# A change to a kernel

A Trainium2 kernel in Tile. Each change is traced through the code before it is run; then its result is given, and at the end why.

## The inputs

From the reference program:

~~~python
kernel_name = 'mk_conv_preact_d2_conv_nchw512_769f76'
~~~

The reference program's inputs, by name, type and shape:

~~~text
x: float32 [2, 512, 64, 64]
L0_conv_dw_w: float32 [512, 1, 3, 3]
L0_conv_dw_b: float32 [512]
L0_conv_ln_g: float32 [512]
L0_conv_ln_b: float32 [512]
L0_conv_off_w: float32 [512, 288]
L0_conv_off_b: float32 [288]
L0_conv_mask_w: float32 [512, 144]
L0_conv_mask_b: float32 [144]
L0_conv_in_w: float32 [512, 512]
L0_conv_in_b: float32 [512]
L0_conv_out_w: float32 [512, 512]
L0_conv_out_b: float32 [512]
L1_conv_Wq: float32 [64, 512]
L1_conv_Wk: float32 [64, 512]
L1_conv_Wv: float32 [512, 512]
L1_conv_align_w: float32 [64]
L1_conv_Wfc: float32 [512, 512]
L1_conv_bfc: float32 [512]
L1_conv_gamma: float32 [512]
L1_conv_beta: float32 [512]
~~~

## The kernel

This version passes the check below. Parts that the changes do not touch are left out, as marked.

~~~python
from collections import deque
from contextlib import ExitStack
import concourse.bass as bass
import concourse.tile as tile
from concourse import mybir
from concourse.masks import make_identity
from concourse._compat import with_exitstack
F32 = mybir.dt.float32
I32 = mybir.dt.int32
AF = mybir.ActivationFunctionType
ALU = mybir.AluOpType
AX = mybir.AxisListType
PSUM = bass.MemoryType.PSUM
DRAM = bass.MemoryType.DRAM
P = 128
NB = 2
C = 512
KB = C // P
H = W = 64
S = H * W
WP = W + 2
NPOS = WP * WP
XPL = 4420
G = 16
CG = C // G
NP = 9
GP = G * NP
CH = 512
NCH = S // CH
ROWS = CH // W
NT = S // P
NQ = NPOS // P
QLAST = NQ * P
CORNERS = (0, 1, WP, WP + 1)
DQ = 64
RND = 12582912.0
EPS = 1e-5
@with_exitstack
def general_path(ctx: ExitStack, tc: tile.TileContext, t_in: dict, out: bass.AP):
# ... lines 40 to 42 left out
    const = ctx.enter_context(tc.tile_pool(name="const", bufs=1))
    dram = ctx.enter_context(tc.tile_pool(name="dram", bufs=1, space=DRAM))
    tables = [dram.tile([NPOS * G, 4 * CG], F32, name=f"table{n}") for n in range(NB)]
    x1_d = [dram.tile([NCH, P, KB, CH], F32, name=f"x1_{n}") for n in range(NB)]
    c0_d = dram.tile([NCH, P, KB, CH], F32, name="c0")
    def load(name, shape, src=None, pool=const):
        t = pool.tile(shape, F32, name=f"{name}_sb")
        nc.sync.dma_start(t, t_in[name] if src is None else src)
        return t
    def load_w(name, cols, pool):
        return load(name, [P, KB, cols], t_in[name].rearrange("(kb p) m -> p kb m", p=P), pool)
    gmat = load("gmat", [P, P])
    ident = const.tile([P, P], F32, name="ident")
    make_identity(nc, ident)
    eps = const.tile([P, 1], F32, name="eps")
    nc.vector.memset(eps, EPS)
    stats2 = [const.tile([P, KB, NCH, 6], F32, name=f"stats2_{n}") for n in range(NB)]
    def group_norm(mv, k, small, psum):
        p1 = psum.tile([P, CH], F32, tag="st", name="gn_p1")
        nc.tensor.matmul(p1[:, : 2 * k], gmat, mv.rearrange("p k s -> p (k s)"), start=True, stop=True)
        gm = small.tile([P, k, 2], F32, name=f"gn_gm{k}")
        nc.vector.tensor_copy(gm.rearrange("p k s -> p (k s)"), p1[:, : 2 * k])
        d = small.tile([P, k], F32, name=f"gn_d{k}")
        nc.vector.tensor_sub(d, mv[:, :, 0], gm[:, :, 0])
        nc.vector.tensor_mul(d, d, d)
        p2 = psum.tile([P, CH], F32, tag="st", name="gn_p2")
        nc.tensor.matmul(p2[:, :k], gmat, d, start=True, stop=True)
        var = small.tile([P, k], F32, name=f"gn_var{k}")
        nc.vector.tensor_add(var, gm[:, :, 1], p2[:, :k])
        nc.scalar.activation(var, var, AF.Sqrt, bias=eps)
        sc = small.tile([P, k], F32, name=f"gn_sc{k}")
        nc.vector.reciprocal(sc, var)
        bi = small.tile([P, k], F32, name=f"gn_bi{k}")
        nc.vector.scalar_tensor_tensor(bi, gm[:, :, 0], -1.0, sc, ALU.mult, ALU.mult)
        return sc, bi
    with ExitStack() as l0:
        wp = l0.enter_context(tc.tile_pool(name="l0w", bufs=1))
        big = l0.enter_context(tc.tile_pool(name="l0big", bufs=4))
        cv = l0.enter_context(tc.tile_pool(name="l0conv", bufs=2))
        gp = l0.enter_context(tc.tile_pool(name="l0gather", bufs=4))
        sm = l0.enter_context(tc.tile_pool(name="l0small", bufs=2))
        ps = l0.enter_context(tc.tile_pool(name="l0ps", bufs=2, space=PSUM))
        xp = wp.tile([P, KB, XPL], F32, name="xp")
        for kb in range(KB):
# ... lines 87 to 90 left out
        in_w = load_w("L0_conv_in_w", C, wp)
# ... lines 92 to 104 left out
        ones = wp.tile([P, P], F32, name="ones_c")
        nc.vector.memset(ones, 1.0 / C)
        def build_table(n):
            for kb in range(KB):
                raw = []
                st = sm.tile([P, 8, 6], F32, name="gn_st")
                for h in range(2):
                    t = big.tile([P, S // 2], F32, tag="big", name="xraw")
# ... lines 113 to 116 left out
                mv = sm.tile([P, 1, 2], F32, name="gn_mv")
# ... lines 118 to 128 left out
            if QLAST < NPOS:
                z = sm.tile([(NPOS - QLAST) * G, 4 * CG], F32, name="zeros")
                nc.vector.memset(z, 0.0)
                nc.sync.dma_start(rows[QLAST * G :, :], z)
            for k in range(NQ):
                quad = big.tile([P, G, 4, CG], F32, tag="big", name="quad")
                for j, d in enumerate(CORNERS):
                    pq = ps.tile([P, C], F32, tag="mm", bufs=4, name="pq")
# ... lines 137 to 152 left out
        def features(n, ch):
            a = cv.tile([P, KB, CH], F32, tag="conv", name="conv")
# ... lines 155 to 166 left out
            def mean_over_c(src):
                p = ps.tile([P, CH], F32, tag="st", name="p_mean")
                for kb in range(KB):
                    nc.tensor.matmul(p, ones, src[:, kb, :], start=(kb == 0), stop=(kb == KB - 1))
                return p
            mu = mean_over_c(a)
            nc.vector.tensor_sub(a, a, mu.unsqueeze(1).to_broadcast([P, KB, CH]))
            f = cv.tile([P, KB, CH], F32, tag="feat", name="feat")
# ... lines 175 to 177 left out
            rstd = sm.tile([P, CH], F32, name="rstd", bufs=1)
# ... lines 179 to 190 left out
        def sampling(n, t):
            f = feats[n, t // 4]
            cols = slice((t % 4) * P, (t % 4 + 1) * P)
            po = ps.tile([P, C], F32, tag="mm", bufs=4, name="po")
# ... lines 195 to 198 left out
            xy = sm.tile([P, 2 * GP], F32, name="xy")
# ... lines 200 to 203 left out
            m = sm.tile([P, G, NP], F32, name="m")
# ... lines 205 to 207 left out
            r = sm.tile([P, 2 * GP], F32, name="r")
# ... lines 209 to 211 left out
            pos = sm.tile([P, GP], F32, name="pos", bufs=1)
            nc.vector.scalar_tensor_tensor(pos, r[:, GP:], float(WP), r[:, :GP], ALU.mult, ALU.add)
            idx = sm.tile([P, GP], I32, name="idx")
            nc.vector.scalar_tensor_tensor(idx, pos, float(G), gidx, ALU.mult, ALU.add)
            yield
            sx = sm.tile([P, G], F32, name="sx")
# ... lines 218 to 224 left out
            wt = sm.tile([P, GP, 4], F32, name="wt")
            lo = sm.tile([P, GP], F32, name="lo", bufs=1)
            hi = sm.tile([P, GP], F32, name="hi", bufs=1)
# ... lines 228 to 235 left out
        urgent, lazy = deque(), deque()
        def step(queue):
            while queue:
                try:
                    next(queue[0])
                    return
                except StopIteration:
                    queue.popleft()
        def drain(queue):
            while queue:
                step(queue)
# ... lines 247 to 250 left out
        for n in range(NB):
            for t in range(NT):
                ch, sub = divmod(t, 4)
                if sub == 0:
                    res = big.tile([P, KB, CH], F32, tag="big", name="res")
                    nc.sync.dma_start(res, x_v[n, :, :, ch * CH : (ch + 1) * CH])
                    dT = big.tile([P, KB, CH], F32, tag="big", name="dT")
# ... lines 258 to 265 left out
                acc = sm.tile([P, G, CG], F32, name="acc")
                for g in range(G):
                    v = gp.tile([P, NP, 4 * CG], F32, name="v")
# ... lines 269 to 282 left out
                pt = ps.tile([P, KB, P], F32, tag="tr", name="p_tr")
# ... lines 284 to 286 left out
                if sub == 3:
                    for cb in range(KB):
                        py = ps.tile([P, C], F32, tag="mm", bufs=4, name="py")
# ... lines 290 to 304 left out
    with ExitStack() as l1:
        xc = l1.enter_context(tc.tile_pool(name="xc", bufs=10))
        bnp = l1.enter_context(tc.tile_pool(name="bnp", bufs=1))
        gamma = load("L1_conv_gamma", [P, KB], None, bnp)
        beta = load("L1_conv_beta", [P, KB], None, bnp)
        bst = bnp.tile([P, KB, NB * NCH, 6], F32, name="bst")
        last = []
        with ExitStack() as at:
            aw = at.enter_context(tc.tile_pool(name="l1w", bufs=1))
            kv = at.enter_context(tc.tile_pool(name="l1kv", bufs=1))
            wk2 = at.enter_context(tc.tile_pool(name="l1work", bufs=2))
            ps = at.enter_context(tc.tile_pool(name="l1ps", bufs=2, space=PSUM))
# ... lines 317 to 321 left out
            ones = aw.tile([P, P], F32, name="ones_k")
            nc.vector.memset(ones, 1.0)
            nmz = aw.tile([P, 4, DQ + 1], F32, name="nmz")
            nc.vector.memset(nmz, 0.0)
            wv = xc.tile([P, KB, C], F32, tag="xc", name="wv")
            nc.sync.dma_start(wv, t_in["L1_conv_Wv"].rearrange("(kb p) m -> p kb m", p=P))
            wc = aw.tile([P, KB, C], F32, name="wc")
            for cb in range(KB):
                pw = ps.tile([P, C], F32, tag="mm", name="pw")
# ... lines 331 to 336 left out
            for n in range(NB):
                mv = wk2.tile([P, KB, 2], F32, name="mv2")
# ... lines 339 to 341 left out
                kT = kv.tile([DQ + 1, S], F32, name="kT")
                nc.vector.memset(kT[DQ : DQ + 1, :], 1.0)
                vt = kv.tile([P, S // P, C], F32, name="vt")
                xs = []
                for ch in range(NCH):
                    xt = xc.tile([P, KB, CH], F32, tag="xc", name="xt")
# ... lines 348 to 354 left out
                    pk = ps.tile([P, CH], F32, tag="mm", name="pk")
# ... lines 356 to 360 left out
                    for sub in range(4):
                        pv = ps.tile([P, C], F32, tag="av", bufs=4, name="pv")
# ... lines 363 to 368 left out
                def queries(qb):
                    pq = ps.tile([P, CH], F32, tag="mm", name="pq")
# ... lines 371 to 374 left out
                    q = wk2.tile([DQ + 1, CH], F32, name="q")
                    nc.scalar.activation(q[:DQ, :], pq[:DQ, :], AF.Tanh)
                    nc.vector.tensor_scalar(q[:DQ, :], q[:DQ, :], al, None, ALU.mult)
                    mx = wk2.tile([P, 4, NCH], F32, name="mx")
                    for qi in range(4):
                        for j in range(NCH):
                            pm = ps.tile([P, CH], F32, tag="mm", name="pm")
# ... lines 382 to 387 left out
                    pn = ps.tile([P, CH], F32, tag="mm", name="pn")
# ... lines 389 to 393 left out
                for qb in range(NCH):
                    qn = queries(qb + 1) if qb + 1 < NCH else None
                    av = [ps.tile([P, CH], F32, tag="av", bufs=4, name=f"av{cb}") for cb in range(KB)]
                    tot = wk2.tile([P, CH], F32, name="tot", bufs=1)
                    def probs(kt):
                        pS = ps.tile([P, CH], F32, tag="st", name="pS")
                        nc.tensor.matmul(pS, kT[:, kt * P : (kt + 1) * P], q, start=True, stop=True)
                        e = wk2.tile([P, CH], F32, name="e", bufs=3)
                        nc.scalar.activation(e, pS, AF.Exp)
                        if kt == 0:
                            nc.vector.tensor_copy(tot, e)
                        else:
                            nc.vector.tensor_add(tot, tot, e)
                        return e
# ... lines 408 to 416 left out
                    pr = ps.tile([P, CH], F32, tag="mm", name="pr")
                    nc.tensor.matmul(pr, ones, tot, start=True, stop=True)
                    rin = wk2.tile([P, CH], F32, name="rin", bufs=1)
                    nc.vector.reciprocal(rin, pr)
                    ct = xc.tile([P, KB, CH], F32, tag="xc", name="ct")
                    for cb in range(KB):
                        nc.vector.tensor_mul(ct[:, cb, :], av[cb], rin)
                        pf = ps.tile([P, CH], F32, tag="mm", name="pf")
# ... lines 425 to 438 left out
        fin = l1.enter_context(tc.tile_pool(name="fin", bufs=4))
        bmv = bnp.tile([P, KB, 2], F32, name="bmv")
        for kb in range(KB):
            nc.vector.bn_aggr(bmv[:, kb, :], bst[:, kb, :, :].rearrange("p a b -> p (a b)"))
        bsc = bnp.tile([P, KB], F32, name="bsc")
# ... lines 444 to 446 left out
        bsh = bnp.tile([P, KB], F32, name="bsh")
        nc.vector.tensor_mul(bsh, bmv[:, :, 0], bsc)
        nc.vector.tensor_sub(bsh, beta, bsh)
        for n in reversed(range(NB)):
            for ch in range(NCH):
                xr = fin.tile([P, KB, CH], F32, name="xr")
                nc.sync.dma_start(xr, x1_d[n][ch])
                if n + 1 < NB:
                    ct = fin.tile([P, KB, CH], F32, name="cr")
# ... lines 456 to 465 left out
WIN = W + 4
PR, PC = 4, 8
SY, SX = PR + 4, PC + 4
SN = SY * SX
PX = W // PC
SEL0 = (PR - 1) * SX + PC - 1
NW = 25
NSEQ = NB * NCH
SUM_MAX = 1e20
SCORE_MAX = 40.0
@with_exitstack
def kernel_body(ctx: ExitStack, tc: tile.TileContext, t_in: dict, out: bass.AP):
    nc = tc.nc
    keep = ctx.enter_context(tc.tile_pool(name="keep", bufs=1))
    far = keep.tile([P, NSEQ], F32, name="far")
    sums = keep.tile([P, 2, 4 * G], F32, name="sums")
    nc.vector.memset(sums, 0.0)
    al = keep.tile([DQ, 2], F32, name="al_f")
# ... lines 484 to 487 left out
    with tc.tile_pool(name="flag", bufs=1) as fp, tc.tile_pool(name="flagps", bufs=1, space=PSUM) as fps:
        ident = fp.tile([P, P], F32, name="ident_f")
        make_identity(nc, ident)
        om1 = fp.tile([P, 1], F32, name="om1")
        nc.vector.tensor_reduce(om1, far, AX.X, ALU.max)
        nc.vector.tensor_scalar(om1, om1, 0.0, 2.0, ALU.is_gt, ALU.mult)
        sm1 = fp.tile([P, 1], F32, name="sm1")
# ... lines 495 to 497 left out
        pt = fps.tile([1, P], F32, name="pt_f")
        nc.tensor.transpose(pt, om1, ident)
        om2 = fp.tile([1, 1], F32, name="om2")
        nc.vector.tensor_reduce(om2, pt, AX.X, ALU.max)
        pa = fps.tile([1, 1], F32, name="pa_f")
        nc.tensor.matmul(pa, al[:, 1:2], al[:, 0:1], start=True, stop=True)
        nc.vector.tensor_max(om2, om2, pa)
        beyond = keep.tile([1, 1], I32, name="beyond")
# ... lines 506 to 511 left out
def window_path(ctx: ExitStack, tc: tile.TileContext, t_in: dict, out: bass.AP, far: bass.AP, sums: bass.AP):
# ... lines 513 to 515 left out
    const = ctx.enter_context(tc.tile_pool(name="wconst", bufs=1))
    dram = ctx.enter_context(tc.tile_pool(name="wdram", bufs=1, space=DRAM))
    x1_d = [dram.tile([NCH, P, KB, CH], F32, name=f"wx1_{n}") for n in range(NB)]
    c0_d = dram.tile([NCH, P, KB, CH], F32, name="wc0")
    wc_d = dram.tile([P, KB, C], F32, name="wvfc")
    v_d = [[dram.tile([P, 7, C // 2], F32, name=f"wv{n}_{k}") for k in range(S // P // 2)] for n in range(NB)]
    def load(name, shape, src=None, pool=const, **kw):
        t = pool.tile(shape, F32, name=f"{name}_sb", **kw)
        nc.sync.dma_start(t, t_in[name] if src is None else src)
        return t
    def load_w(name, cols, pool, **kw):
        return load(name, [P, KB, cols], t_in[name].rearrange("(kb p) m -> p kb m", p=P), pool, **kw)
    gmat = load("gmat", [P, P])
    ident = const.tile([P, P], F32, name="ident")
    make_identity(nc, ident)
    eps = const.tile([P, 1], F32, name="eps")
    nc.vector.memset(eps, EPS)
    stats2 = [const.tile([P, KB, NCH, 6], F32, name=f"stats2_{n}") for n in range(NB)]
    def group_norm_steps(mv, k, small, psum, result):
        p1 = psum.tile([P, CH], F32, tag="mm", name="gn_p1")
        nc.tensor.matmul(p1[:, : 2 * k], gmat, mv.rearrange("p k s -> p (k s)"), start=True, stop=True)
        yield
        gm = small.tile([P, k, 2], F32, name=f"gn_gm{k}")
        nc.vector.tensor_copy(gm.rearrange("p k s -> p (k s)"), p1[:, : 2 * k])
        d = small.tile([P, k], F32, name=f"gn_d{k}")
        nc.vector.tensor_sub(d, mv[:, :, 0], gm[:, :, 0])
        nc.vector.tensor_mul(d, d, d)
        yield
        p2 = psum.tile([P, CH], F32, tag="mm", name="gn_p2")
        nc.tensor.matmul(p2[:, :k], gmat, d, start=True, stop=True)
        yield
        var = small.tile([P, k], F32, name=f"gn_var{k}")
        nc.vector.tensor_add(var, gm[:, :, 1], p2[:, :k])
        nc.scalar.activation(var, var, AF.Sqrt, bias=eps)
        yield
        sc = small.tile([P, k], F32, name=f"gn_sc{k}")
        nc.vector.reciprocal(sc, var)
        bi = small.tile([P, k], F32, name=f"gn_bi{k}")
        nc.vector.scalar_tensor_tensor(bi, gm[:, :, 0], -1.0, sc, ALU.mult, ALU.mult)
        result += [sc, bi]
    def group_norm(mv, k, small, psum):
        result = []
        for _ in group_norm_steps(mv, k, small, psum, result):
            pass
        return result
    with ExitStack() as l0:
        wp = l0.enter_context(tc.tile_pool(name="w0w", bufs=1))
        io = l0.enter_context(tc.tile_pool(name="w0io", bufs=1))
        cv = l0.enter_context(tc.tile_pool(name="w0conv", bufs=1))
        sm = l0.enter_context(tc.tile_pool(name="w0small", bufs=1))
        ps = l0.enter_context(tc.tile_pool(name="w0ps", bufs=4, space=PSUM))
        xt_d = [dram.tile([WIN, WIN, C], F32, name=f"xt_{n}") for n in range(NB)]
        xn = wp.tile([P, KB, ROWS + 2, W], F32, name="xn")
        bt = wp.tile([P, G, 2 * PX, PR * PC], F32, name="bt")
        awT = wp.tile([P, G, P], F32, name="awT")
        img = [bt.rearrange("p g q d -> p (g q d)")[:, h * S : (h + 1) * S] for h in range(2)]
        img += [
            io.tile([P, PX, C], F32, tag="patch", name=f"img{h}", bufs=2).rearrange("p q c -> p (q c)") for h in range(2)
        ]
        for kb in range(KB):
            for h in range(2):
                eng = nc.sync if h else nc.scalar
                eng.dma_start(img[kb][:, h * (S // 2) : (h + 1) * (S // 2)], x_v[0, :, kb, h * (S // 2) : (h + 1) * (S // 2)])
        in_w = load_w("L0_conv_in_w", C, wp)
        in_b = load("L0_conv_in_b", [P, KB], t_in["L0_conv_in_b"].rearrange("(kb p) -> p kb", p=P), wp)
        dw_w = load("L0_conv_dw_w", [P, KB, 9], None, wp)
        dw_b = load("L0_conv_dw_b", [P, KB], None, wp)
        ln_g = load("L0_conv_ln_g", [P, KB], None, wp)
        ln_b = load("L0_conv_ln_b", [P, KB], None, wp)
        om_w = wp.tile([P, KB, 3, NP, G], F32, name="om_w_pg")
        om_b = wp.tile([P, 3, NP, G], F32, name="om_b_pg")
        om_w0 = cv.tile([P, KB, 3 * GP], F32, tag="feat", name="om_w_sb")
        nc.sync.dma_start(om_w0, t_in["om_w"].rearrange("(kb p) m -> p kb m", p=P))
        om_b0 = cv.tile([P, 3 * GP], F32, tag="dT", name="om_b_sb", bufs=2)
        nc.sync.dma_start(om_b0, t_in["om_b"].partition_broadcast(P))
        for kb in range(KB):
# ... lines 592 to 595 left out
        ones = wp.tile([P, P], F32, name="ones_c")
        nc.vector.memset(ones, 1.0 / C)
        id32 = wp.tile([P, 32], F32, name="id32")
# ... lines 599 to 601 left out
        sel = wp.tile([P, SEL0 + SN], F32, name="sel")
# ... lines 603 to 607 left out
        edge = io.tile([P, C], F32, tag="res", name="edge", bufs=4)
# ... lines 609 to 615 left out
        def image_stats(n):
            mv = sm.tile([P, KB, 2], F32, name="gn_mv")
            size = CH if n == 0 else CH // 2
            pieces, ahead = deque((kb, h) for kb in range(KB) for h in range(S // size)), deque()
            for kb in range(KB):
                st = sm.tile([P, 16, 6], F32, name="gn_st")
                for h in range(S // size):
                    if n == 0:
                        t = img[kb][:, h * size : (h + 1) * size]
                    else:
                        while len(ahead) < 3 and pieces:
                            k2, h2 = pieces.popleft()
                            ahead.append(io.tile([P, size], F32, name="xraw", bufs=3))
# ... lines 629 to 637 left out
            gn[n] = [sm.tile([P, KB], F32, name=f"gn_{k}{n}") for k in ("scale", "bias")]
            nc.vector.tensor_copy(gn[n][0], sc)
            nc.vector.tensor_copy(gn[n][1], bi)
        def project(i):
# ... lines 642 to 646 left out
            def read(kb):
                if i == 0:
                    raws.append(img[kb][:, lo * W : hi * W].rearrange("p (r c) -> p r c", c=W))
                else:
                    t = io.tile([P, ROWS + 2, W], F32, name="raw", bufs=3)
                    nc.sync.dma_start(t[:, : hi - lo, :].rearrange("p r c -> p (r c)"), x_v[n, :, kb, lo * W : hi * W])
                    raws.append(t[:, : hi - lo, :])
# ... lines 654 to 668 left out
            for t in range(ROWS // 2):
                pq = ps.tile([P, C], F32, tag="mm", name="pq")
# ... lines 671 to 676 left out
                xj = io.tile([P, C], F32, name="xj", bufs=2)
# ... lines 678 to 682 left out
        def features(i):
            a = cv.tile([P, KB, CH], F32, tag="conv", name="conv")
            def tap_of(kb, tap):
                dy, dx = tap // 3, tap % 3 - 1
                acc = a[:, kb, :].rearrange("p (r c) -> p r c", c=W)
                src = xn[:, kb, dy : dy + ROWS, max(dx, 0) : W + min(dx, 0)]
                return acc[:, :, max(-dx, 0) : W + min(-dx, 0)], src, dw_w[:, kb, tap : tap + 1]
# ... lines 690 to 693 left out
            for kb in range(KB):
# ... lines 695 to 699 left out
                if kb == 1:
                    tot = sm.tile([P, CH], F32, tag="tot", name="tot")
# ... lines 702 to 705 left out
            def mean_over_c(tot):
                p = ps.tile([P, CH], F32, tag="mm", name="p_mean")
                nc.tensor.matmul(p, ones, tot, start=True, stop=True)
                return p
# ... lines 710 to 712 left out
            f = cv.tile([P, KB, CH], F32, tag="feat", name="feat")
            for kb in range(KB):
                nc.scalar.activation(f[:, kb, :], a[:, kb, :], AF.Square)
                if kb == 1:
                    sq = sm.tile([P, CH], F32, tag="tot", name="sq")
# ... lines 718 to 722 left out
            rstd = sm.tile([P, CH], F32, tag="tot", name="rstd")
# ... lines 724 to 736 left out
        def weights(i):
            f = feats.pop(i)
            o = sm.tile([P, 3, NP, 4 * G], F32, name="o")
            aw = sm.tile([P, 5, 5, 4 * G], F32, name="aw")
            nc.gpsimd.memset(aw.rearrange("p y x q -> p (y x q)"), 0.0)
            for t in range(4):
                po = ps.tile([P, CH], F32, tag="mm", name="po")
# ... lines 744 to 757 left out
            tx = sm.tile([P, 2, 3, NP, 4 * G], F32, tag="tx", name="tx")
# ... lines 759 to 767 left out
            sx = sm.tile([P, 4 * G], F32, name="sx")
            nc.vector.tensor_reduce(sx, m.rearrange("p k q -> p q k"), AX.X, ALU.add)
            rs = sm.tile([P, 4 * G], F32, name="rs")
# ... lines 771 to 775 left out
            my = sm.tile([P, 3, NP, 4 * G], F32, name="my")
# ... lines 777 to 780 left out
            for k in (4, 0, 1, 2, 3, 5, 6, 7, 8):
                kx, ky = divmod(k, 3)
                dst = aw[:, ky : ky + 3, kx : kx + 3, :]
                pk = dst if k == 4 else sm.tile([P, 3, 3, 4 * G], F32, tag="pk", name="pk")
# ... lines 785 to 791 left out
            at = sm.tile([P, G, 4, 32], F32, tag="tx", name="at")
# ... lines 793 to 796 left out
            for b in range(4):
                pt = ps.tile([P, 4, P], F32, tag="mm", name="p_tr")
# ... lines 799 to 803 left out
        def fetch(i, s):
            if i >= NSEQ:
                return
            n, ch = divmod(i, NCH)
            t = io.tile([P, PX, C], F32, name="patch", bufs=2)
            for p in range(PX):
                nc.sync.dma_start(
                    t[:SN, p, :], xt_d[n][ch * ROWS + PR * s : ch * ROWS + PR * s + SY, PC * p : PC * p + SX, :]
                )
            patches[i, s] = t
        def sample(i):
            n, ch = divmod(i, NCH)
            at = [awT[32 * t : 32 * t + NW].rearrange("w g (c s r p) -> w c r g s p", c=2, s=2, r=PR) for t in range(4)]
            for d0 in range(0, PR * PC, 4):
                pb = ps.tile([P, 4, 2 * PX * G], F32, tag="big", bufs=2, name="pb")
# ... lines 819 to 828 left out
            def read(cb):
                res[cb] = io.tile([P, CH], F32, name="res", bufs=4)
                nc.sync.dma_start(res[cb], x_v[n, :, cb, ch * CH : (ch + 1) * CH])
            dT = cv.tile([P, KB, CH], F32, tag="dT", name="dT", bufs=2)
            for s in range(2):
                xp = patches.pop((i, s))
                for cb in range(KB):
                    pa = ps.tile([P, PX, 4, PR * PC], F32, tag="big", bufs=2, name="pa")
# ... lines 837 to 853 left out
            for cb in range(KB):
                py = ps.tile([P, CH], F32, tag="mm", name="py")
# ... lines 856 to 865 left out
        def run(*generators):
            for gen in generators:
                for _ in gen:
                    pass
        class Chain:
            def __init__(self, stage, i):
                self.steps = stage(i) if 0 <= i < NSEQ else iter(())
            def __call__(self, steps=1):
                for _ in range(steps):
                    next(self.steps, None)
            def rest(self):
                for _ in self.steps:
                    pass
        def period(y, v, m, w, f, g, p, more):
            p()
            y()
            v(4)
            f(4)
            y()
            for taps in (9, 7, 6, 6):
                m(2)
                w()
                more()
                f(taps)
                w()
                more()
            w()
            m()
            w()
            m()
            f()
            y()
            f()
            m()
            p()
            w(2)
            y(2)
            w()
            m()
            p()
            f()
            w(2)
            p()
            y(2)
            f()
            y()
            m()
            p()
            more()
            for k, steps in enumerate((1, 2, 2, 2)):
                p()
                w(steps)
                if k == 0:
                    f()
                p()
                more()
                if k < 3:
                    m()
                if k == 0:
                    f()
                if k == 2:
                    g()
            w()
        def value_weights():
            wv, wf = [cv.tile([P, KB, C], F32, tag="dT", name=name, bufs=2) for name in ("wv", "wf")]
            nc.sync.dma_start(wv, t_in["L1_conv_Wv"].rearrange("(kb p) m -> p kb m", p=P))
            nc.sync.dma_start(wf, t_in["wfcT"].rearrange("(kb p) m -> p kb m", p=P))
            for cb in range(KB):
                pw = ps.tile([P, C], F32, tag="mm", name="pw")
                for kb in range(KB):
                    nc.tensor.matmul(
                        pw, wv[:, kb, cb * P : (cb + 1) * P], wf[:, kb, :], start=(kb == 0), stop=(kb == KB - 1)
                    )
                t = io.tile([P, C], F32, tag="res", name="wc_part", bufs=4)
                nc.scalar.copy(t, pw)
                nc.sync.dma_start(wc_d[:, cb, :], t)
                yield
        def output_bias():
            pb = ps.tile([P, C], F32, tag="mm", name="p_bias")
            for cb in range(KB):
                for kb in range(KB):
                    nc.tensor.matmul(
                        pb[:, cb : cb + 1], out_w[:, kb, cb * P : (cb + 1) * P], in_b[:, kb : kb + 1],
                        start=(kb == 0), stop=(kb == KB - 1),
                    )
            nc.vector.tensor_add(out_b, out_b, pb[:, :KB])
            yield
# ... lines 953 to 957 left out
        fetch(0, 1)
        later, y, f = image_stats(1), Chain(sample, NSEQ), Chain(features, 2)
        with tc.manual_schedule():
            f()
            for i in range(NSEQ):
                if i == NCH - 3:
                    run(later)
                w, m, g = Chain(weights, i + 1), Chain(sample, i), Chain(features, i + 3)
                period(y, v, m, w, f, g, Chain(project, i + 3), lambda: next(later, None))
                y, v, f = m, w, g
            y.rest()
    with ExitStack() as l1, tc.manual_schedule():
        cp = l1.enter_context(tc.tile_pool(name="w1c", bufs=NCH))
        bnp = l1.enter_context(tc.tile_pool(name="w1bnp", bufs=1))
        bst = bnp.tile([P, KB, NB * NCH, 6], F32, name="bst")
        last, res = [], []
        HC = C // 2
        HQ = CH // 2
        NPAIR = S // P // 2
        with ExitStack() as at, ExitStack() as inner:
            aw = at.enter_context(tc.tile_pool(name="w1w", bufs=1))
            wk = at.enter_context(tc.tile_pool(name="w1work", bufs=2))
            iw = inner.enter_context(tc.tile_pool(name="w1in", bufs=1, side="right"))
            vw = inner.enter_context(tc.tile_pool(name="w1v", bufs=3, side="right"))
            vv = inner.enter_context(tc.tile_pool(name="w1vv", bufs=3, side="right"))
            ps = at.enter_context(tc.tile_pool(name="w1ps", bufs=1, space=PSUM))
            def bank(i, name):
                return ps.tile([P, CH], F32, tag=f"A{i}", name=name)
            class Bank:
                def tile(self, shape, dtype, tag, name):
                    return ps.tile(shape, dtype, tag="A1", name=name)
            wkq = iw.tile([P, 2, KB, 2, DQ], F32, name="wkq")
            al = iw.tile([P, 1], F32, name="al2")
            for h in range(2):
                nc.sync.dma_start(wkq[:, h, :, h, :], t_in["wkT"].rearrange("(kb p) m -> p kb m", p=P))
                nc.sync.dma_start(wkq[:, h, :, 1 - h, :], t_in["wqT"].rearrange("(kb p) m -> p kb m", p=P))
                nc.sync.dma_start(al[h * DQ : (h + 1) * DQ, :], t_in["L1_conv_align_w"])
            ones = iw.tile([P, P], F32, name="ones_k")
            nc.vector.memset(ones, 1.0)
            def chunk(n, ch):
                t = cp.tile([P, KB, CH], F32, tag="c", name="xt")
                (nc.scalar if n else nc.sync).dma_start(t, x1_d[n][ch])
                return t
            def load_pixels(n, i):
                pair = [chunk(n, 2 * i + h) for h in range(2)]
                return pair, [cp.tile([P, 2, 2, CH], F32, tag="c", name=name) for name in ("xsa", "xsb")]
            def sum_pixels(engine, pair, sums):
                (a1, a2), (sa, sb) = [x.rearrange("p (j r) q -> p j r q", j=2) for x in pair], sums
                engine.tensor_add(sa[:, 0], a2[:, 0], a2[:, 1])
                engine.tensor_sub(sa[:, 1], sa[:, 0], a1[:, 0])
                engine.tensor_sub(sb[:, 0], a1[:, 0], a2[:, 0])
                engine.tensor_sub(sb[:, 1], a1[:, 1], sa[:, 1])
            def value_output():
                t = wk.tile([P, KB, C], F32, tag="x", name="wc", bufs=1)
                nc.sync.dma_start(t, wc_d)
                return t
            def sum_value_output(wc):
                t = wk.tile([P, 2, 4, HC], F32, tag="tx", name="wcs", bufs=1)
                b = wc.rearrange("p (j r) (l c) -> p j r l c", j=2, l=2)
                nc.vector.tensor_sub(t[:, :, 0, :], b[:, 0, :, 1, :], b[:, 0, :, 0, :])
                nc.vector.tensor_sub(t[:, :, 1, :], b[:, 1, :, 1, :], t[:, :, 0, :])
                nc.vector.tensor_sub(t[:, :, 2, :], b[:, 1, :, 1, :], b[:, 0, :, 1, :])
                nc.vector.tensor_sub(t[:, :, 3, :], t[:, :, 1, :], b[:, 1, :, 0, :])
                return t
            def normalize(t, sc, bi):
                for kb in range(KB):
                    nc.scalar.activation(
                        t[:, kb, :], t[:, kb, :], AF.Identity, bias=bi[:, kb : kb + 1], scale=sc[:, kb : kb + 1]
                    )
            pixels = {0: load_pixels(0, 0)}
            wc = value_output()
            pixels[1] = load_pixels(0, 1)
            mv = bnp.tile([P, NB * KB, 2], F32, name="mv2")
            for k in range(NB * KB):
                nc.vector.bn_aggr(mv[:, k, :], stats2[k // KB][:, k % KB, :, :].rearrange("p a b -> p (a b)"))
            both = group_norm(mv, NB * KB, bnp, Bank())
            norms = [[t[:, n * KB : (n + 1) * KB] for t in both] for n in range(NB)]
            w7 = aw.tile([P, 2, 7, HC], F32, name="w7")
            bfc = load("L1_conv_bfc", [P, KB], None, aw)
            gamma = load("L1_conv_gamma", [P, KB], None, bnp)
            beta = load("L1_conv_beta", [P, KB], None, bnp)
            for x in pixels[0][0]:
                normalize(x, *norms[0])
            sum_pixels(nc.vector, *pixels[0])
            wcs = sum_value_output(wc)
            kq = iw.tile([P, NCH, CH], F32, name="kq")
            qs, tots, made, vs, v7s = {}, {}, {}, {}, {}
            def queries(qb):
                rows = slice(DQ * (1 - qb % 2), DQ * (2 - qb % 2))
                nc.vector.tensor_scalar(kq[rows, qb, :], kq[rows, qb, :], al[rows], None, ALU.mult)
                q = vw.tile([P, CH], F32, name="q", bufs=2)
                for h in range(2):
                    nc.vector.tensor_copy(q[h * DQ : (h + 1) * DQ, :], kq[rows, qb, :])
                qs[qb] = q
            def produce(qb, kp):
                pS = ps.tile([P, 2, CH], F32, tag="st", name="pS")
# ... lines 1054 to 1058 left out
                e = vw.tile([P, 4, HQ], F32, name="e")
                nc.scalar.activation(e.rearrange("p a q -> p (a q)"), pS.rearrange("p h q -> p (h q)"), AF.Exp)
                tt = vw.tile([P, 3, HQ], F32, name="tt")
                t3 = wk.tile([P, HQ], F32, name="t3", bufs=NPAIR + 2)
# ... lines 1063 to 1067 left out
                if kp == 0:
                    tots[qb] = vw.tile([P, CH], F32, name="tot", bufs=2)
# ... lines 1070 to 1074 left out
            def operands(b, tt):
                return (b(0), b(2), tt[:, 0, :], tt[:, 1, :], b(3), tt[:, 2, :])
            def values(n, i, t):
                cols = slice(t * P, (t + 1) * P)
                (x1, x2), (sa, sb) = pixels[i]
                products = (
                    (x1[:, 0:2], wc[:, 0:2, :HC]), (x1[:, 2:4], wc[:, 2:4, :HC]), (sa[:, 1], wcs[:, :, 1, :]),
                    (sa[:, 0], wcs[:, :, 0, :]), (sb[:, 1], wc[:, 2:4, HC:]), (sb[:, 0], wcs[:, :, 2, :]),
                    (x2[:, 2:4], wcs[:, :, 3, :]),
                )
                p = []
                for j, (a, b) in enumerate(products):
                    if j % 2 == 0:
                        pv = bank((4 * t + j // 2) % 6, "pv")
                    p.append(pv[:, (j % 2) * HC : (j % 2 + 1) * HC])
                    for r in range(2):
                        nc.tensor.matmul(p[j], a[:, r, cols], b[:, r, :], start=(r == 0), stop=(r == 1))
                v = vv.tile([P, 7, HC], F32, name="v")
                u = vw.tile([P, 4, HQ], F32, tag="e", name="u")
                nc.scalar.copy(u[:, 0, :], p[0])
                nc.vector.tensor_add(v[:, 0, :], u[:, 0, :], p[1])
                nc.vector.tensor_add(u[:, 1, :], u[:, 0, :], p[2])
                nc.vector.tensor_add(u[:, 2, :], u[:, 1, :], p[3])
                nc.vector.tensor_add(u[:, 3, :], u[:, 2, :], p[4])
                nc.vector.tensor_add(v[:, 5, :], u[:, 2, :], p[5])
                nc.vector.tensor_add(u[:, 1, :], u[:, 1, :], p[5])
                nc.vector.tensor_sub(v[:, 1, :], u[:, 1, :], p[6])
                nc.vector.tensor_add(v[:, 3, :], u[:, 3, :], v[:, 5, :])
                nc.vector.tensor_sub(v[:, 2, :], v[:, 3, :], v[:, 0, :])
                nc.vector.tensor_sub(v[:, 6, :], v[:, 0, :], u[:, 3, :])
                nc.vector.tensor_sub(v[:, 4, :], v[:, 1, :], v[:, 2, :])
                nc.sync.dma_start(v_d[n][4 * i + t], v)
            def output_weights(wf):
                nc.scalar.copy(w7[:, :, 0, :], wf[0][:, :, 0, :])
                nc.scalar.copy(w7[:, :, 1, :], wf[1][:, :, 0, :])
                nc.scalar.copy(w7[:, :, 5, :], wf[1][:, :, 1, :])
                nc.vector.tensor_sub(w7[:, :, 6, :], wf[0][:, :, 0, :], wf[0][:, :, 1, :])
                nc.vector.tensor_add(w7[:, :, 3, :], wf[0][:, :, 1, :], wf[1][:, :, 1, :])
                nc.vector.tensor_sub(w7[:, :, 2, :], w7[:, :, 3, :], w7[:, :, 0, :])
                nc.vector.tensor_sub(w7[:, :, 4, :], w7[:, :, 1, :], w7[:, :, 2, :])
            def load_values(n, kp, queue=nc.sync):
                v = vv.tile([P, 7, HC], F32, name="v")
                queue.dma_start(v[:, :6, :], v_d[n][kp][:, :6, :])
                return v
            def load_seventh(n, kp):
                v = wk.tile([P, HC], F32, name="v7", bufs=13)
                nc.sync.dma_start(v, v_d[n][kp][:, 6, :])
                return v
            for n in range(NB):
# ... lines 1124 to 1126 left out
                for j in range(2 if n == 0 else 0):
                    wf.append(vv.tile([P, 7, HC], F32, name="v")[:, :4, :].rearrange("p (r i) c -> p r i c", r=2))
# ... lines 1129 to 1132 left out
                for i in range(NCH // 2):
# ... lines 1134 to 1136 left out
                    pk = ps.tile([P, 2, CH], F32, tag="st", name="pk")
# ... lines 1138 to 1147 left out
                    for t in range(4):
                        values(n, i, t)
                        if wf and i == 0 and t == 0:
                            output_weights(wf)
                        if t in (0, 1) and i + 1 < NCH // 2:
                            normalize(pixels[i + 1][0][t], sc, bi)
                            if t:
                                sum_pixels(nc.gpsimd, *pixels[i + 1])
                        if i + 1 == NCH // 2 and t in (1, 2):
                            produce(0, t - 1)
                ready = [load_values(n, kp, nc.scalar) for kp in range(2)]
                rest = iter(())
                for qb in range(NCH):
                    acc = {}
                    for kp in range(NPAIR + 2):
                        if kp + 2 < NPAIR:
                            produce(qb, kp + 2)
                        if kp == NPAIR - 1:
                            pr = ps.tile([P, 2, CH], F32, tag="st", name="pr")[:, 0, :]
# ... lines 1167 to 1169 left out
                            tx = wk.tile([P, 2, 4, HQ], F32, tag="tx", name="tx", bufs=1)
# ... lines 1171 to 1174 left out
                            rin = wk.tile([P, CH], F32, name="rin", bufs=1)
# ... lines 1176 to 1179 left out
                        if kp == 2:
                            xq = wk.tile([P, KB, CH], F32, tag="x", name="xq", bufs=1)
# ... lines 1182 to 1207 left out
                    ct = cp.tile([P, KB, CH], F32, tag="c", name="ct")
                    u = wk.tile([P, 2, 2, HQ], F32, tag="u", name="u", bufs=1)
# ... lines 1210 to 1216 left out
                    if n + 1 == NB and qb + 1 == NCH:
                        inner.close()
                        rp = l1.enter_context(tc.tile_pool(name="w1res", bufs=NCH, side="right", reuse_waits="tile"))
                        for ch in range(NCH):
                            res.append(rp.tile([P, KB, CH], F32, tag="xr", name="xr"))
# ... lines 1222 to 1252 left out
                    def finish_chunk(qb=qb, ct=ct, p7=p7, rin=rin):
                        t = wk.tile([P, 2, 2, HQ], F32, tag="u", name="t7", bufs=1)
# ... lines 1255 to 1277 left out
        fin = l1.enter_context(tc.tile_pool(name="w1fin", bufs=3, reuse_waits="tile"))
        def fetch(ch):
            tiles = []
            for k, src in enumerate((c0_d, x1_d[0])):
                pool, tag = (fin, f"r{k}") if ch < 3 else ((cp, "c"), (rp, "xr"))[k]
                tiles.append(pool.tile([P, KB, CH], F32, tag=tag, name=f"r{k}"))
                nc.sync.dma_start(tiles[k], src[ch])
            return tiles
        ready = [fetch(ch) for ch in range(3)]
        bmv = bnp.tile([P, KB, 2], F32, name="bmv")
        for kb in range(KB):
            nc.vector.bn_aggr(bmv[:, kb, :], bst[:, kb, :, :].rearrange("p a b -> p (a b)"))
        bsc = bnp.tile([P, KB], F32, name="bsc")
# ... lines 1291 to 1293 left out
        bsh = bnp.tile([P, KB], F32, name="bsh")
# ... lines 1295 to 1332 left out
def kernel(**inputs):
# ... lines 1334 to 1337 left out
    for name, a in _arrays(inputs).items():
        arrays[f"in_{name}"] = a
        aps[name] = nc.dram_tensor(f"in_{name}", a.shape, mybir.dt.from_np(a.dtype), kind="ExternalInput").ap()
    out = nc.dram_tensor("out_0", (NB, C, H, W), F32, kind="ExternalOutput").ap()
# ... lines 1342 to 1346 left out
~~~

## The check

Each version is built for the chip and then run in the instruction-level simulator with its race detector on. The run must end, and the outputs must be finite and agree with the reference within bounds. A version can fail by a data race, a semaphore race, a deadlock, NaN or inf, wrong values, a read of memory that it has not written, or a refusal by the build. The simulator fills memory that was never written with NaN and refuses most reads of bytes that still belong to an earlier tile. Tile gives a tile its slot at its first write; tiles of one tag take their slots in the order in which the code first writes them, while other ready work may be reordered; a deadlock over slots is found when the kernel is built.

## Change 1, to the kernel above

~~~diff
--- before.py
+++ after.py
@@ -531,6 +531,7 @@
     eps = const.tile([P, 1], F32, name="eps")
     nc.vector.memset(eps, EPS)
     stats2 = [const.tile([P, KB, NCH, 6], F32, name=f"stats2_{n}") for n in range(NB)]
+    norm0 = []
     def group_norm_steps(mv, k, small, psum, result):
         p1 = psum.tile([P, CH], F32, tag="mm", name="gn_p1")
         nc.tensor.matmul(p1[:, : 2 * k], gmat, mv.rearrange("p k s -> p (k s)"), start=True, stop=True)
@@ -566,6 +567,7 @@
         ps = l0.enter_context(tc.tile_pool(name="w0ps", bufs=4, space=PSUM))
         xt_d = [dram.tile([WIN, WIN, C], F32, name=f"xt_{n}") for n in range(NB)]
         xn = wp.tile([P, KB, ROWS + 2, W], F32, name="xn")
+        in_w = wp.tile([P, KB, C], F32, name="in_w")
         bt = wp.tile([P, G, 2 * PX, PR * PC], F32, name="bt")
         awT = wp.tile([P, G, P], F32, name="awT")
         img = [bt.rearrange("p g q d -> p (g q d)")[:, h * S : (h + 1) * S] for h in range(2)]
@@ -576,7 +578,7 @@
             for h in range(2):
                 eng = nc.sync if h else nc.scalar
                 eng.dma_start(img[kb][:, h * (S // 2) : (h + 1) * (S // 2)], x_v[0, :, kb, h * (S // 2) : (h + 1) * (S // 2)])
-        in_w = load_w("L0_conv_in_w", C, wp)
+        nc.sync.dma_start(in_w, t_in["L0_conv_in_w"].rearrange("(kb p) m -> p kb m", p=P))
         in_b = load("L0_conv_in_b", [P, KB], t_in["L0_conv_in_b"].rearrange("(kb p) -> p kb", p=P), wp)
         dw_w = load("L0_conv_dw_w", [P, KB, 9], None, wp)
         dw_b = load("L0_conv_dw_b", [P, KB], None, wp)
@@ -926,6 +928,40 @@
                 if k == 2:
                     g()
             w()
+        def next_to_last(y, v, m, w):
+            y()
+            w(8)
+            v(4)
+            y(2)
+            for steps in (1, 1, 2, 1):
+                m(2)
+                w(steps)
+            m()
+            for k in range(4):
+                w(2)
+                m()
+                y((2, 2, 1, 0)[k])
+            w(2)
+            m(3)
+        def image_norm(n):
+            mv = const.tile([P, KB, 2], F32, name=f"mv2_{n}")
+            for k in range(KB):
+                nc.vector.bn_aggr(mv[:, k, :], stats2[n][:, k, :, :].rearrange("p a b -> p (a b)"))
+            yield
+            yield from group_norm_steps(mv, KB, const, ps, norm0)
+        def last_period(y, v, m, _):
+            norm = image_norm(0)
+            y()
+            v(4)
+            for steps in (2, 2, 2, 1):
+                m(2)
+                y(steps)
+                next(norm, None)
+            for _ in range(8):
+                m()
+                next(norm, None)
+            for _ in norm:
+                pass
         def value_weights():
             wv, wf = [cv.tile([P, KB, C], F32, tag="dT", name=name, bufs=2) for name in ("wv", "wf")]
             nc.sync.dma_start(wv, t_in["L1_conv_Wv"].rearrange("(kb p) m -> p kb m", p=P))
@@ -963,11 +999,15 @@
                 if i == NCH - 3:
                     run(later)
                 w, m, g = Chain(weights, i + 1), Chain(sample, i), Chain(features, i + 3)
+                if i + 2 >= NSEQ:
+                    (next_to_last if i + 1 < NSEQ else last_period)(y, v, m, w)
+                    y, v = m, w
+                    continue
                 period(y, v, m, w, f, g, Chain(project, i + 3), lambda: next(later, None))
                 y, v, f = m, w, g
             y.rest()
     with ExitStack() as l1, tc.manual_schedule():
-        cp = l1.enter_context(tc.tile_pool(name="w1c", bufs=NCH))
+        cp = l1.enter_context(tc.tile_pool(name="w1c", bufs=NCH, reuse_waits="tile"))
         bnp = l1.enter_context(tc.tile_pool(name="w1bnp", bufs=1))
         bst = bnp.tile([P, KB, NB * NCH, 6], F32, name="bst")
         last, res = [], []
@@ -977,7 +1017,7 @@
         with ExitStack() as at, ExitStack() as inner:
             aw = at.enter_context(tc.tile_pool(name="w1w", bufs=1))
             wk = at.enter_context(tc.tile_pool(name="w1work", bufs=2))
-            iw = inner.enter_context(tc.tile_pool(name="w1in", bufs=1, side="right"))
+            iw = inner.enter_context(tc.tile_pool(name="w1in", bufs=1, side="right", reuse_waits="tile"))
             vw = inner.enter_context(tc.tile_pool(name="w1v", bufs=3, side="right"))
             vv = inner.enter_context(tc.tile_pool(name="w1vv", bufs=3, side="right"))
             ps = at.enter_context(tc.tile_pool(name="w1ps", bufs=1, space=PSUM))
@@ -985,21 +1025,23 @@
                 return ps.tile([P, CH], F32, tag=f"A{i}", name=name)
             class Bank:
                 def tile(self, shape, dtype, tag, name):
-                    return ps.tile(shape, dtype, tag="A1", name=name)
+                    return ps.tile(shape, dtype, tag="A5", name=name)
             wkq = iw.tile([P, 2, KB, 2, DQ], F32, name="wkq")
             al = iw.tile([P, 1], F32, name="al2")
-            for h in range(2):
-                nc.sync.dma_start(wkq[:, h, :, h, :], t_in["wkT"].rearrange("(kb p) m -> p kb m", p=P))
-                nc.sync.dma_start(wkq[:, h, :, 1 - h, :], t_in["wqT"].rearrange("(kb p) m -> p kb m", p=P))
-                nc.sync.dma_start(al[h * DQ : (h + 1) * DQ, :], t_in["L1_conv_align_w"])
+            pixels = {}
+            def first_loads():
+                for h in range(2):
+                    nc.scalar.dma_start(wkq[:, h, :, h, :], t_in["wkT"].rearrange("(kb p) m -> p kb m", p=P))
+                    nc.scalar.dma_start(wkq[:, h, :, 1 - h, :], t_in["wqT"].rearrange("(kb p) m -> p kb m", p=P))
+                    nc.scalar.dma_start(al[h * DQ : (h + 1) * DQ, :], t_in["L1_conv_align_w"])
             ones = iw.tile([P, P], F32, name="ones_k")
             nc.vector.memset(ones, 1.0)
-            def chunk(n, ch):
+            def chunk(n, ch, queue):
                 t = cp.tile([P, KB, CH], F32, tag="c", name="xt")
-                (nc.scalar if n else nc.sync).dma_start(t, x1_d[n][ch])
+                queue.dma_start(t, x1_d[n][ch])
                 return t
             def load_pixels(n, i):
-                pair = [chunk(n, 2 * i + h) for h in range(2)]
+                pair = [chunk(n, 2 * i + h, nc.scalar if n or i == 0 else nc.sync) for h in range(2)]
                 return pair, [cp.tile([P, 2, 2, CH], F32, tag="c", name=name) for name in ("xsa", "xsb")]
             def sum_pixels(engine, pair, sums):
                 (a1, a2), (sa, sb) = [x.rearrange("p (j r) q -> p j r q", j=2) for x in pair], sums
@@ -1024,14 +1066,18 @@
                     nc.scalar.activation(
                         t[:, kb, :], t[:, kb, :], AF.Identity, bias=bi[:, kb : kb + 1], scale=sc[:, kb : kb + 1]
                     )
-            pixels = {0: load_pixels(0, 0)}
+            pixels[0] = load_pixels(0, 0)
+            first_loads()
             wc = value_output()
             pixels[1] = load_pixels(0, 1)
-            mv = bnp.tile([P, NB * KB, 2], F32, name="mv2")
-            for k in range(NB * KB):
-                nc.vector.bn_aggr(mv[:, k, :], stats2[k // KB][:, k % KB, :, :].rearrange("p a b -> p (a b)"))
-            both = group_norm(mv, NB * KB, bnp, Bank())
-            norms = [[t[:, n * KB : (n + 1) * KB] for t in both] for n in range(NB)]
+            def second_norm():
+                mv = bnp.tile([P, KB, 2], F32, name="mv2")
+                for k in range(KB):
+                    nc.vector.bn_aggr(mv[:, k, :], stats2[1][:, k, :, :].rearrange("p a b -> p (a b)"))
+                yield
+                yield from group_norm_steps(mv, KB, bnp, Bank(), norms[1])
+            norms = [norm0, []]
+            later = second_norm()
             w7 = aw.tile([P, 2, 7, HC], F32, name="w7")
             bfc = load("L1_conv_bfc", [P, KB], None, aw)
             gamma = load("L1_conv_gamma", [P, KB], None, bnp)
@@ -1149,6 +1195,9 @@
                         values(n, i, t)
                         if wf and i == 0 and t == 0:
                             output_weights(wf)
+                        if n == 0 and i == 0 and t:
+                            for _ in range(4 - t):
+                                next(later, None)
                         if t in (0, 1) and i + 1 < NCH // 2:
                             normalize(pixels[i + 1][0][t], sc, bi)
                             if t:
~~~

### Trace

1. Hunks, in order.
- `norm0 = []` is a Python list in `window_path`.
- `in_w` becomes an early `wp` tile `[P, KB, C]`, filled by one `nc.sync` DMA in place of `load_w`.
- New `next_to_last`, `image_norm` and `last_period` touch `const` tiles (`mv2_0`, `gn_*4`) and `ps` tag `mm`.
- The loop branches when `i + 2 >= NSEQ`.
- `cp` and `iw` get `reuse_waits="tile"`.
- `Bank` moves from tag A1 to A5.
- `wkq` and `al` loads move into `first_loads` on `nc.scalar`; `chunk` takes a queue.
- The joint norm of 8 columns becomes `norms = [norm0, []]` plus the generator `second_norm`, stepped after `values`.

2. `in_w`. Shape `[P, KB, C]` equals the shape inside `load_w`, and the source rearrange is the same. The Python name is unchanged, so the later readers in the left-out lines of `project` find the same bytes. The DMA writes all KB*C elements. The size in `wp` is the same, 8 KiB per partition. This closes.

3. Which i take the new branch? NSEQ = 2*8 = 16, so i = 14 calls `next_to_last` and i = 15 calls `last_period`. The dropped arguments at i = 14 are p = project(17), g = features(17) and f. At i = 13, `period` received f = features(15) and g = Chain(features, 16), which is `iter(())`. So f at i = 14 is empty. `run(later)` at i = 5 exhausted the statistics generator, so `more` does nothing either. Nothing live is dropped.

4. Are the step counts kept? In `period`, w runs 8 in the taps loop, then 1+1+2+1+2 = 7, then 1+2+2+2 = 7, then 1: 23. In `next_to_last`, w is 8 + (1+1+2+1) + 8 + 2 = 23. For m, `period` gives 8+5+3 = 16; `next_to_last` gives 8+1+4+3 = 16; `last_period` gives 8+8 = 16. For y, `period` gives 1+1+1+2+2+1 = 8; `next_to_last` gives 1+2+2+2+1 = 8; `last_period` gives 1+2+2+2+1 = 8. v(4) appears in all. weights(15) thus gets 23 steps and then 4, and sample(15) gets 16 and then `y.rest()`. Counts agree.

5. Does the relative order hurt one-slot tiles? In `period`, y step 8 comes after m step 12. In `next_to_last`, y reaches 3 before m starts, 5 after m 10, 7 after m 11 and 8 after m 12. y is never later than in `period`, so `res` (4 slots) and `dT` (2 slots) free no later against m. In `last_period` y is at 8 when m is at 8. v(4), which fills `awT`, still follows the first y and precedes m. This closes.

6. One order is new: `w(8)` precedes `v(4)` at i = 14. v still has its four steps of transposes of `at` to issue, and `at` has tag `tx` in `sm` with bufs=1. weights(15) will write its own `tx` under that tag. Would eight steps reach that write? That would ask for the slot before `at`'s reads are issued, a deadlock if those reads wait for work behind that write. Before `tx` the printed code has `for t in range(4)` with a `po` each, and `period` gives that part eight calls in four rounds of `m(2) w() ... w()`. Two yields per t would put `tx` past step 8. The yields are left out (`weights`), so this stays an open risk and not a finding. `o` and `aw` of weights(14) were consumed before `at` was complete, so the early memset of `aw` is only a tracked write after read.

7. `image_norm(0)` in `last_period`. `stats2[0]` belongs to image 0, chunks 0 to 7, whose samples are finished by i = 15. `ps` is read from the enclosing scope while it is still the l0 pool, and the l1 rebinding comes later. The nexts: 1 is bn_aggr, 2 is the p1 matmul, 3 is gm and d, 4 is p2, 5 is var and Sqrt, 6 is sc and bi. Up to 12 calls are made, then `for _ in norm`. `result += [sc, bi]` changes `norm0` in place, giving two entries. `const` outlives l0, and each name is written once there, so bufs=1 suffices.

8. PSUM in that span. p1 is live across `m(2)` and `y(2)`; m uses mainly tag `big`, and y's tail uses `py` on `mm`. v has finished and w is empty, so `mm` (4 slots) holds p1 plus at most the `py` tiles of two steps. That fits. The matmul targets `p1[:, :8]` with start=True in its own bank, so no other open group loses its written bits.

9. `second_norm` steps. At n = 0, i = 0 the calls are 3, 2 and 1 after t = 1, 2, 3, which is 6. The generator has 1 + 4 yields and a last part, so the sixth call runs `result += [sc, bi]` and absorbs the stop. `norms[1]` is full before n = 1 starts. `stats2[1]` is complete after `y.rest()`. Lines 1124 to 1126, where sc and bi are taken, are left out; nothing printed reads `norms[1]` earlier.

10. A5 against `values`. Banks for t = 0: 0,1,2,3; t = 1: 4,5,0,1; t = 2: 2,3,4,5; t = 3: 0,1,2,3. p1 on A5 comes after t = 1's A5 tile has its reads `p[2]`, `p[3]` issued, and the `gm` copy is issued in the same group of three. t = 2 then writes A5 for j = 6, read by the `tensor_sub` into `v[:, 1]`. p2 follows, and `var` reads it in the very next call. t = 3 does not touch A5. No tile is read after its successor's first write, so no slot cycle forms. Tags A0 to A5 plus `st` of two banks make 8 banks, as before.

11. Queues. `pixels[0]` and `first_loads` issue on scalar, `wc` and `pixels[1]` on sync. Both are plain HWDGE copies, and the Trainium skill's DMA page allows either engine for them. Order between queues is not needed: readers of `wkq`, `al` and the chunks wait through tile dependencies, and the loads of `x1_d[0]`, a DRAM tile, wait for its stores in the same way. The loads write all of `wkq`: for h = 0 halves 0 and 1, for h = 1 halves 1 and 0; `al` gets rows 0:64 and 64:128. `first_loads` is called once, before the reads.

12. `reuse_waits="tile"` on `cp` and `iw`. Could a tile land on l0 bytes still in use? The same argument already serves `w1res` and `w1fin`, where tiles replace closed pools; by its name it narrows the wait to overlapping tiles. The printed lines show no untracked access to l0 tiles; `img` and similar are views of tiles. The early scalar DMAs wait only on earlier-issued work, so no cycle follows from program order.

13. Names: `later` in l1 is rebound after the l0 lambda's last use. `chunk` has a new required argument, and its only printed caller supplies it. Space grows by a few small `const` tiles, while `mv2` in `bnp` halves.

14. Weighing: no certain fault was found. The riskiest new access is `w(8)` before `v(4)` over the single `tx` slot, supported only by the eight-call pattern of `period`. Next is the narrower reuse wait. The matching totals 23/16/8 and the exact six calls of `second_norm` point to a working version. Forecast: it passes, with a deadlock as the chief alternative.

Verdict before the run: it passes the check (chance of passing: 76 in 100).

### Result

The version passed the check.

## Why change 1 passed

A near version deadlocked:

~~~text
DeadlockException: Deadlock detected!
Tile pv_7405 (needed by I-7406, InstMatmult from kernel.py::1137) is waiting for a slot of tag 'A5' of pool 'w1ps' (bufs=1); all of that tag's slots are held by gn_p1_7380.
If the tiles on a line above must be live at the same time, raise bufs= for their tag or give some of them another tag.
  line 1391, in kernel: with tile.TileContext(nc) as tc:
~~~

From that version to this one:

~~~diff
--- before.py
+++ after.py
@@ -1197,5 +1197,5 @@
                             output_weights(wf)
                         if n == 0 and i == 0 and t:
-                            for _ in range(2 if t < 3 else 4):
+                            for _ in range(4 - t):
                                 next(later, None)
                         if t in (0, 1) and i + 1 < NCH // 2:
~~~

The easiest place to break is `second_norm`, threaded between calls of `values`. Its tiles share tag `A5`, one slot, with `pv`. For t = 2, `bank((4 * t + j // 2) % 6, "pv")` gives A2, A3, A4, A5, so `values(0, 0, 2)` asks for A5 at j = 6. Under `tc.manual_schedule()`, every read of `gn_p1` must be issued before that.

In this version `range(4 - t)` makes three calls after t = 1: `bn_aggr`, the `gn_p1` matmul, then the copy into `gm`, its only read. The slot can pass on. Two calls after t = 2 write `gn_p2` and read it in `tensor_add(var, ...)`. t = 3 uses A0 to A3, and the sixth call adds `sc` and `bi`.

The near version made two calls after t = 1. It stopped at the yield behind the `gn_p1` matmul; the copy came only after the t = 2 values. The message names exactly that: `pv_7405` waits for `A5`, held by `gn_p1_7380`. The deciding rule: a one-slot tag cannot serve a new tile while the holder's read stands, in its engine's fixed order, behind work that needs the new tile. That deadlock is found while building, so nothing reaches a chip.

The trace in hindsight. The forecast was right. Step 10 decided it: it counted the banks for t = 0 to 3 and saw that the `gm` copy falls in "the same group of three", before the A5 tile at j = 6. Step 9 supplied the six calls, 3 + 2 + 1. The pass settles, for build and simulator only, the doubt of step 6 (`w(8)` before `v(4)` over tag `tx`), which rested on left-out lines of `weights`. Step 8 (tags used by `sample`) and step 12 (what `reuse_waits="tile"` does) rested partly on left-out code or the parameter's name; no failure came of either.

To carry over. When a generator's steps are threaded between calls that rotate through one-slot PSUM tags in manual order, compute for each pause which tile is still unread and whether the next call asks for its tag.
